# Prologue reordering across four engines, one packed bias load, early activation-table calls, regrouped row broadcasts, and a new order inside the vector engine's step

A Trainium2 kernel in raw Bass, reviewed for correctness before it was run.

## The reference

~~~python
import numpy as np
import jax
import jax.numpy as jnp
def _softmax(x, axis=-1):
    return jax.nn.softmax(x, axis=axis)
def _gelu(x):
    return jax.nn.gelu(x, approximate=True)
def _silu(x):
    return jax.nn.silu(x)
def _sigmoid(x):
    return jax.nn.sigmoid(x)
def _layernorm(x, axis=-1, eps=1e-05):
    m = jnp.mean(x, axis=axis, keepdims=True)
    v = jnp.var(x, axis=axis, keepdims=True)
    return (x - m) / jnp.sqrt(v + eps)
def _scatter_add(tgt, idx, src, axis=0):
    return tgt.at[idx].add(src)
def _segment_sum(src, seg, n):
    return jax.ops.segment_sum(src, seg, n)
kernel_name = 'mk_cond_resid_d2_seqx_r4_254f24'
def setup_inputs(seed: int=0):
    np.random.seed(seed)
    _w = jnp.asarray
    def _rec_inputs():
        import jax
        import jax.numpy as jnp
        _rk = jax.random.key(seed)
        x = 4.136e-05 + 0.9999 * jax.random.normal(jax.random.fold_in(_rk, 1), (32, 256, 256), jnp.float32)
        _lenS = 256 - jax.random.randint(jax.random.fold_in(_rk, 7), (32,), 0, max(1, 256 // 4) + 1, jnp.int32)
        _lenS2 = 256 - jax.random.randint(jax.random.fold_in(_rk, 8), (32,), 0, max(1, 256 // 4) + 1, jnp.int32)
        cond_1024 = -0.00499425 + 1.0058 * jax.random.normal(jax.random.fold_in(_rk, 11), (32, 256), jnp.float32)
        return (x, cond_1024)
    x, cond_1024 = _rec_inputs()
    def _L0_cond_setup():
        import jax, jax.numpy as jnp
        import numpy as np
        B, N, D, C = (32, 64, 256, 256)
        key = jax.random.key(seed)
        k1, k2, k3, k4 = jax.random.split(key, 4)
        scale = 1.0 / np.sqrt(D)
        return {'encoded_utterance': jax.random.normal(k1, (B, D), dtype=jnp.float32), 'element_embeddings': jax.random.normal(k2, (B, N, D), dtype=jnp.float32), 'weight_matrix': jax.random.normal(k3, (2 * D, C), dtype=jnp.float32) * scale, 'W_proj': jax.random.normal(k4, (D, D), dtype=jnp.float32) * scale, 'b_proj': jnp.zeros((D,), dtype=jnp.float32)}
    _L0_cond_all = _L0_cond_setup()
    _L0_cond_in = {k: v for k, v in _L0_cond_all.items() if k in ('weight_matrix', 'W_proj', 'b_proj')}
    del _L0_cond_all
    def _L1_cond_setup():
        import jax, jax.numpy as jnp
        import numpy as np
        D = 256
        key = jax.random.key(seed)
        ks = jax.random.split(key, 12)
        sc_in = 1.0 / np.sqrt(D)
        sc_in2 = 1.0 / np.sqrt(2 * D)
        inp = {'X1': jax.random.normal(ks[0], (8, D), dtype=jnp.float32), 'X2': jax.random.normal(ks[1], (8, 512, D), dtype=jnp.float32), 'Wq1': jax.random.normal(ks[2], (D, D), dtype=jnp.float32) * sc_in, 'bq1': jax.random.normal(ks[3], (D,), dtype=jnp.float32) * 0.01, 'Wq2': jax.random.normal(ks[4], (D, D), dtype=jnp.float32) * sc_in, 'bq2': jax.random.normal(ks[5], (D,), dtype=jnp.float32) * 0.01, 'Wk1': jax.random.normal(ks[6], (D, D), dtype=jnp.float32) * sc_in, 'bk1': jax.random.normal(ks[7], (D,), dtype=jnp.float32) * 0.01, 'Wk2': jax.random.normal(ks[8], (D, D), dtype=jnp.float32) * sc_in, 'bk2': jax.random.normal(ks[9], (D,), dtype=jnp.float32) * 0.01, 'Wv': jax.random.normal(ks[10], (2 * D, D), dtype=jnp.float32) * sc_in2, 'bv': jax.random.normal(ks[11], (D,), dtype=jnp.float32) * 0.01, 'alpha': jnp.float32(0.5)}
        return inp
    _L1_cond_all = _L1_cond_setup()
    _L1_cond_in = {k: v for k, v in _L1_cond_all.items() if k in ('Wq1', 'bq1', 'Wq2', 'bq2', 'Wk1', 'bk1', 'Wk2', 'bk2', 'Wv', 'bv', 'alpha')}
    del _L1_cond_all
    return {'x': x, 'cond_1024': cond_1024, 'L0_cond_weight_matrix': _L0_cond_in['weight_matrix'], 'L0_cond_W_proj': _L0_cond_in['W_proj'], 'L0_cond_b_proj': _L0_cond_in['b_proj'], 'L1_cond_Wq1': _L1_cond_in['Wq1'], 'L1_cond_bq1': _L1_cond_in['bq1'], 'L1_cond_Wq2': _L1_cond_in['Wq2'], 'L1_cond_bq2': _L1_cond_in['bq2'], 'L1_cond_Wk1': _L1_cond_in['Wk1'], 'L1_cond_bk1': _L1_cond_in['bk1'], 'L1_cond_Wk2': _L1_cond_in['Wk2'], 'L1_cond_bk2': _L1_cond_in['bk2'], 'L1_cond_Wv': _L1_cond_in['Wv'], 'L1_cond_bv': _L1_cond_in['bv'], 'L1_cond_alpha': _L1_cond_in['alpha']}
def reference(x, cond_1024, L0_cond_weight_matrix, L0_cond_W_proj, L0_cond_b_proj, L1_cond_Wq1, L1_cond_bq1, L1_cond_Wq2, L1_cond_bq2, L1_cond_Wk1, L1_cond_bk1, L1_cond_Wk2, L1_cond_bk2, L1_cond_Wv, L1_cond_bv, L1_cond_alpha):
    import jax
    import jax.numpy as jnp
    def _L0_cond_ref(encoded_utterance, element_embeddings, weight_matrix, W_proj, b_proj):
        import jax, jax.numpy as jnp
        import numpy as np
        B, N, D, C = (32, 64, 256, 256)
        u = jax.nn.gelu(encoded_utterance @ W_proj + b_proj, approximate=False)
        W_u, W_e = (weight_matrix[:D], weight_matrix[D:])
        logits = (u @ W_u)[:, None, :] + jnp.einsum('bnd,dc->bnc', element_embeddings, W_e)
        return logits
    def _L1_cond_ref(X1, X2, Wq1, bq1, Wq2, bq2, Wk1, bk1, Wk2, bk2, Wv, bv, alpha):
        import jax, jax.numpy as jnp
        import numpy as np
        D = 256
        B, S, Dm = X2.shape
        X1e = jnp.broadcast_to(X1[:, None, :], (B, S, Dm))
        X = jnp.concatenate([X1e, X2], axis=-1)
        Q1 = X1e @ Wq1 + bq1
        K1 = X1e @ Wk1 + bk1
        Q2 = X2 @ Wq2 + bq2
        K2 = X2 @ Wk2 + bk2
        V = X @ Wv + bv
        s = 1.0 / jnp.sqrt(jnp.float32(Dm))
        A1 = jnp.einsum('bqd,bkd->bqk', Q1, K1) * s
        A2 = jnp.einsum('bqd,bkd->bqk', Q2, K2) * s
        A = jax.nn.softmax(A2, axis=-1) - alpha * jax.nn.softmax(A1, axis=-1)
        return jnp.einsum('bqk,bkd->bqd', A, V)
    x = x + _L0_cond_ref(cond_1024, x, L0_cond_weight_matrix, L0_cond_W_proj, L0_cond_b_proj)
    x = x + _L1_cond_ref(cond_1024, x, L1_cond_Wq1, L1_cond_bq1, L1_cond_Wq2, L1_cond_bq2, L1_cond_Wk1, L1_cond_bk1, L1_cond_Wk2, L1_cond_bk2, L1_cond_Wv, L1_cond_bv, L1_cond_alpha)
    return x
_drawn_inputs = setup_inputs
def setup_inputs(seed=0):
    import zlib
    import numpy as np
    out = dict(_drawn_inputs(seed))
    spreads = {'L0_cond_b_proj': (0.0, 0.1)}
    factors = {'L1_cond_bq2': 24.952, 'L1_cond_bk2': 64.0, 'L1_cond_bv': 8.0}
    for name, (base, spread) in spreads.items():
        noise = np.random.default_rng([zlib.crc32(name.encode()), seed]).standard_normal(out[name].shape)
        drawn = base * np.exp(spread * noise) if base else spread * noise
        out[name] = jnp.asarray(drawn.astype(out[name].dtype))
    for name, factor in factors.items():
        out[name] = (out[name] * factor).astype(out[name].dtype)
    return out
~~~

## The kernel before

This version passed the check below.

~~~python
from contextlib import ExitStack
import concourse.bass as bass
from concourse import mybir
ALU = mybir.AluOpType
ACT = mybir.ActivationFunctionType
AX = mybir.AxisListType
F32 = mybir.dt.float32
F32R = mybir.dt.float32r
P = 128
def build(nc, x, cond, Wul, Wp, bp, Wq1, bq1, Wq2, bq2, Wk1, bk1, Wk2, bk2, Wv, bv, alpha, out):
    B, S, D = x.shape
    DT = D // P
    ST = S // P
    SCALE = float(D) ** -0.5
    assert DT == 2 and ST == 2 and B % 2 == 0 and B >= 6
    BIAS = {"bp": bp, "bq1": bq1, "bk1": bk1, "bq2": bq2, "bk2": bk2, "bv": bv}
    BROW = {n: i for i, n in enumerate(BIAS)}
    x_rows = x.rearrange("b (p t) d -> b p (t d)", t=ST)
    out_rows = out.rearrange("b (p t) d -> b p (t d)", t=ST)
    with ExitStack() as ctx:
        def sb(name, shape, dt=F32):
            return ctx.enter_context(nc.sbuf_tensor(name, shape, dt))
        def ps(name, shape):
            return ctx.enter_context(nc.psum_tensor(name, shape, F32))
        def sem(name):
            return ctx.enter_context(nc.semaphore(name))
        we_in = sb("we_in", [P, DT, D])
        wu_in = sb("wu_in", [P, DT, D])
        wp_in = sb("wp_in", [P, DT, D])
        wq1_in = sb("wq1_in", [P, DT, D])
        wk1_in = sb("wk1_in", [P, DT, D])
        wq2_in = sb("wq2_in", [P, DT, D])
        wk2_in = sb("wk2_in", [P, DT, D])
        wv_in = sb("wv_in", [P, 2, DT, D])
        cond_in = sb("cond_in", [B, D])
        bias_in = sb("bias_in", [len(BIAS), D])
        alpha_in = sb("alpha_in", [P, 1])
        ident = sb("ident", [P, P])
        eye = sb("eye", [P, DT, D])
        ones = sb("ones", [P, P])
        wT = sb("wT", [P, DT, D])
        w_nat = sb("w_nat", [P, DT, D])
        g1T = sb("g1T", [P, DT, D])
        g2T = sb("g2T", [P, DT, D])
        m_h = sb("m_h", [P, DT, D], F32R)
        m_l = sb("m_l", [P, DT, D], F32R)
        zw_h = sb("zw_h", [P, DT, 2 * D], F32R)
        zw_l = sb("zw_l", [P, DT, 2 * D], F32R)
        condT = sb("condT", [P, DT, B])
        biasT = sb("biasT", [P, DT, len(BIAS)])
        uT = sb("uT", [P, DT, B])
        rT = sb("rT", [P, DT, B])
        aT = sb("aT", [P, DT, B])
        kappaT = sb("kappaT", [P, DT, B])
        a_kappa = sb("a_kappa", [P, DT, B])
        gT = sb("gT", [P, B, DT])
        q1T = sb("q1T", [P, DT, B])
        q1_k1 = sb("q1_k1", [P, DT, B])
        cT = sb("cT", [P, DT, B])
        rowT = sb("rowT", [P, DT, B])
        w_row = sb("w_row", [B, D])
        row = sb("row", [B, D])
        rows_flat = sb("rows_flat", [33, B, D])
        row_all = sb("row_all", [P, B, D])
        w_all = sb("w_all", [P, B, D])
        a_kappa_col = sb("a_kappa_col", [P, B])
        a1_neg = sb("a1_neg", [P, B])
        a1_diff = sb("a1_diff", [P, B])
        a1_exp = sb("a1_exp", [P, B])
        a1_sum = sb("a1_sum", [P, B])
        a1_rec = sb("a1_rec", [P, B])
        alpha_p1 = sb("alpha_p1", [P, B])
        neg_alpha_p1 = sb("neg_alpha_p1", [P, B])
        a_row_sum = sb("a_row_sum", [P, B])
        x_nat = sb("x_nat", [P, 2, ST, D])
        x_h = sb("x_h", [P, 2, DT, S], F32R)
        x_l = sb("x_l", [P, 2, DT, S], F32R)
        t_h = sb("t_h", [P, DT, S], F32R)
        t_l = sb("t_l", [P, DT, S], F32R)
        v_h = sb("v_h", [P, ST, D], F32R)
        v_l = sb("v_l", [P, ST, D], F32R)
        x_w = sb("x_w", [P, ST, D])
        shift = sb("shift", [P, 2, ST])
        neg_max = sb("neg_max", [P, ST])
        neg_top = sb("neg_top", [P, ST])
        exp_bias = sb("exp_bias", [P, ST])
        e_nat = sb("e_nat", [P, ST, S])
        den = sb("den", [P, ST])
        r_den = sb("r_den", [P, ST])
        a_nat = sb("a_nat", [P, ST, S])
        a_h = sb("a_h", [P, ST, S], F32R)
        a_l = sb("a_l", [P, ST, S], F32R)
        o_sb = sb("o_sb", [P, 2, ST, D])
        xt_ps = ps("xt_ps", [P, DT, S])
        t_ps = ps("t_ps", [P, DT, S])
        s_ps = ps("s_ps", [P, ST, S])
        at_ps = ps("at_ps", [P, ST, S])
        vo_ps = ps("vo_ps", [P, 2, ST, 2 * D])
        ld = {n: sem("ld_" + n) for n in ("we", "wu", "wp", "wq1", "wk1", "wq2", "wk2", "wv", "cond", "bias", "alpha")}
        x_loaded = [sem("x_loaded0"), sem("x_loaded1")]
        eye_zero = sem("eye_zero")
        eye_made = sem("eye_made")
        ones_made = sem("ones_made")
        prep_pe = {n: sem("pe_" + n) for n in ("cond", "wT", "u", "rT", "g1", "g2", "a_kappa", "m", "z", "g", "w_row",
                                               "heads", "sums", "row")}
        prep_sb = {n: sem("sb_" + n) for n in ("cond", "wT", "wnat", "u", "rT", "g1", "g2", "a_kappa", "products", "mh", "ml",
                                               "zh", "zl", "wh", "wl", "g", "w_row", "q1", "heads", "a1_neg", "sums", "a1_exp",
                                               "a1_sum", "a1_rec", "alpha_p1", "p1_columns", "c_scaled", "rowT", "row")}
        w_moved = sem("w_moved")
        row_moved = sem("row_moved")
        w_spread = sem("w_spread")
        row_spread = sem("row_spread")
        xt_done, t_done, s_done, v_done, at_done, av_done = (sem(n) for n in ("xt_done", "t_done", "s_done", "v_done", "at_done", "av_done"))
        xh_done, th_done, e_done, a_done, vh_done, ah_done = (
            sem(n) for n in ("xh_done", "th_done", "e_done", "a_done", "vh_done", "ah_done"))
        xl_done, tl_done, shift_done, max_done, top_done, bias_done, rden_done, vl_done, al_done, o_done = (
            sem(n) for n in ("xl_done", "tl_done", "shift_done", "max_done", "top_done", "bias_done", "rden_done",
                             "vl_done", "al_done", "o_done"))
        o_stored = [sem("o_stored0"), sem("o_stored1")]
        wT_ps = vo_ps[:, 0, 0, :].rearrange("p (t n) -> p t n", t=DT)
        g1_ps = vo_ps[:, 0, 1, :].rearrange("p (t n) -> p t n", t=DT)
        g2_ps = vo_ps[:, 1, 0, :].rearrange("p (t n) -> p t n", t=DT)
        z_ps = vo_ps[:, 1, 1, :].rearrange("p (t n) -> p t n", t=DT)
        m_ps = t_ps
        def pieces(bank):
            flat = bank[:].rearrange("p t n -> p (t n)")
            return [flat[:, n:n + DT * B].rearrange("p (t b) -> p t b", t=DT) for n in range(0, flat.shape[1], DT * B)]
        u_ps, rT_ps, a_ps, kappa_ps, g_ps = pieces(s_ps)[:5]
        condT_ps, q1_ps, k1_ps, c_ps, sums_ps = pieces(at_ps)[:5]
        biasT_ps = pieces(at_ps)[5][:, :, 0:len(BIAS)]
        w_ps = at_ps[0:B, 0, :]
        row_ps = at_ps[0:B, 0, :]
        def one(i):
            return slice(i, i + 1) if isinstance(i, int) else bass.ds(i, 1)
        def bias_of(name, t):
            return biasT[:, t, BROW[name]:BROW[name] + 1]
        block = ctx.enter_context(nc.Block())
        RUNS = [(0, 4), (4, 18), (18, B)]
        @block.sync
        def _(sp):
            def weight(dst, src, name):
                sp.dma_start(dst, src.rearrange("(t p) n -> p t n", p=P)).then_inc(ld[name], 16)
            weight(we_in[:], Wul[D:2 * D, :], "we")
            weight(wp_in[:], Wp, "wp")
            weight(wq2_in[:], Wq2, "wq2")
            weight(wk2_in[:], Wk2, "wk2")
            weight(wu_in[:], Wul[0:D, :], "wu")
            for b in range(2):
                sp.dma_start(x_nat[:, b].rearrange("p t d -> p (t d)"), x_rows[b]).then_inc(x_loaded[b], 16)
            sp.dma_start(wv_in[:].rearrange("p h t n -> p (h t) n"), Wv.rearrange("(a p) n -> p a n", p=P)).then_inc(ld["wv"], 16)
            weight(wq1_in[:], Wq1, "wq1")
            weight(wk1_in[:], Wk1, "wk1")
            def load(j, slot):
                sp.wait_ge(xt_done, j - 1)
                sp.wait_ge(shift_done, j - 1)
                sp.dma_start(x_nat[:, slot].rearrange("p t d -> p (t d)"), x_rows[j]).then_inc(x_loaded[slot], 16)
            def store(j, slot):
                sp.wait_ge(o_done, j + 1)
                sp.dma_start(out_rows[j], o_sb[:, slot].rearrange("p t d -> p (t d)")).then_inc(o_stored[slot], 16)
            sp.wait_ge(prep_sb["w_row"], 1)
            sp.dma_start(rows_flat[32:33], w_row[:]).then_inc(w_moved, 16)
            load(2, 0)
            sp.wait_ge(prep_sb["row"], 1)
            sp.dma_start(rows_flat[0:1], row[:]).then_inc(row_moved, 16)
            load(3, 1)
            load(4, 0)
            store(0, 0)
            with sp.Fori(2, B - 4, 2) as i:
                for n in range(2):
                    load(i + (n + 3), (n + 1) % 2)
                    store(i + (n - 1), (n + 1) % 2)
            for i in range(B - 4, B):
                if i + 3 < B:
                    load(i + 3, (i + 1) % 2)
                store(i - 1, (i + 1) % 2)
            store(B - 1, 1)
            for slot in range(2):
                sp.wait_ge(o_stored[slot], 16 * (B // 2))
        @block.gpsimd
        def _(pool):
            nc.gpsimd.memset(ident[:], 0.0).then_inc(eye_zero, 1)
            pool.wait_ge(eye_zero, 1)
            nc.gpsimd.affine_select(out=ident[:], in_=ident[:], compare_op=ALU.not_equal, fill=1.0,
                                    base=0, pattern=[[-1, P]], channel_multiplier=1).then_inc(eye_made, 1)
            nc.gpsimd.memset(eye[:], 0.0).then_inc(eye_zero, 1)
            pool.wait_ge(eye_zero, 2)
            nc.gpsimd.affine_select(out=eye[:], in_=eye[:], compare_op=ALU.not_equal, fill=1.0,
                                    base=0, pattern=[[P, DT], [-1, D]], channel_multiplier=1).then_inc(eye_made, 1)
            nc.gpsimd.memset(ones[:], 1.0).then_inc(ones_made, 1)
            for n, (b0, b1) in enumerate(RUNS):
                if n == 0:
                    pool.wait_ge(w_moved, 16)
                nc.gpsimd.partition_broadcast(w_all[:, b0:b1, :], rows_flat[32:33, b0:b1, :]).then_inc(w_spread, 1)
                if n == 0:
                    pool.wait_ge(row_moved, 16)
                nc.gpsimd.partition_broadcast(row_all[:, b0:b1, :], rows_flat[0:1, b0:b1, :]).then_inc(row_spread, 1)
        @block.tensor
        def _(pe):
            mm = nc.tensor.matmul
            def weight_product(dst, lhs, rhs):
                for t in range(DT):
                    for c in range(DT):
                        last = mm(dst[:, t, :], lhs[:, c, t * P:(t + 1) * P], rhs[:, c, :], start=(c == 0), stop=(c == DT - 1))
                return last
            def vector_product(dst, terms):
                for t in range(DT):
                    steps = [(w[:, c, t * P:(t + 1) * P], vT[:, c, :]) for w, vT in terms for c in range(DT)]
                    for n, (w, vT) in enumerate(steps):
                        last = mm(dst[:, t, :], w, vT, start=(n == 0), stop=(n == len(steps) - 1))
                return last
            def x_transpose(j, slot):
                for d in range(DT):
                    for s in range(ST):
                        last = nc.tensor.transpose(xt_ps[:, d, s * P:(s + 1) * P], x_nat[:, slot, s, d * P:(d + 1) * P], ident[:])
                last.then_inc(xt_done, 1)
            pe.wait_ge(eye_made, 1)
            pe.wait_ge(ld["cond"], 16)
            for c in range(DT):
                nc.tensor.transpose(condT_ps[:, c, :], cond_in[:, c * P:(c + 1) * P], ident[0:B, 0:B])
            pe.wait_ge(ld["bias"], 16 * len(BIAS))
            for c in range(DT):
                last = nc.tensor.transpose(biasT_ps[:, c, :], bias_in[:, c * P:(c + 1) * P], ident[0:len(BIAS), 0:len(BIAS)])
            last.then_inc(prep_pe["cond"], 1)
            pe.wait_ge(ld["we"], 16)
            for c in range(DT):
                for e in range(DT):
                    last = nc.tensor.transpose(wT_ps[:, c, e * P:(e + 1) * P], we_in[:, e, c * P:(c + 1) * P], ident[:])
            last.then_inc(prep_pe["wT"], 1)
            pe.wait_ge(prep_sb["cond"], 1)
            pe.wait_ge(ld["wp"], 16)
            vector_product(u_ps, [(wp_in, condT)]).then_inc(prep_pe["u"], 1)
            pe.wait_ge(prep_sb["wT"], 1)
            pe.wait_ge(ld["wq2"], 16)
            weight_product(g1_ps, wq2_in, wT).then_inc(prep_pe["g1"], 1)
            pe.wait_ge(prep_sb["u"], 1)
            pe.wait_ge(ld["wu"], 16)
            vector_product(rT_ps, [(wu_in, uT)]).then_inc(prep_pe["rT"], 1)
            pe.wait_ge(ld["wk2"], 16)
            weight_product(g2_ps, wk2_in, wT).then_inc(prep_pe["g2"], 1)
            pe.wait_ge(x_loaded[0], 16)
            x_transpose(0, 0)
            pe.wait_ge(prep_sb["rT"], 1)
            vector_product(a_ps, [(wq2_in, rT)])
            vector_product(kappa_ps, [(wk2_in, rT)]).then_inc(prep_pe["a_kappa"], 1)
            pe.wait_ge(prep_sb["g1"], 1)
            pe.wait_ge(prep_sb["g2"], 1)
            weight_product(m_ps, g1T, g2T).then_inc(prep_pe["m"], 1)
            pe.wait_ge(prep_sb["a_kappa"], 1)
            for c in range(DT):
                last = mm(w_ps, kappaT[:, c, :], g1T[:, c, :], start=(c == 0), stop=(c == DT - 1))
            last.then_inc(prep_pe["w_row"], 1)
            vector_product(g_ps, [(g2T, aT)]).then_inc(prep_pe["g"], 1)
            pe.wait_ge(ld["wv"], 16)
            weight_product(z_ps, wT, wv_in[:, 1]).then_inc(prep_pe["z"], 1)
            def split_product(dst, l_h, l_l, r_h, r_l, first=True):
                steps = [(l, r, c) for c in range(2) for l, r in ((l_h, r_h), (l_h, r_l), (l_l, r_h))]
                for n, (l, r, c) in enumerate(steps):
                    last = mm(dst, l(c), r(c), start=(first and n == 0), stop=(n == len(steps) - 1), skip_group_check=True)
                return last
            def queries(slot):
                for e in range(DT):
                    c0 = slice(e * P, (e + 1) * P)
                    last = split_product(t_ps[:, e, :], lambda c: m_h[:, c, c0], lambda c: m_l[:, c, c0],
                                         lambda c: x_h[:, slot, c, :], lambda c: x_l[:, slot, c, :])
                last.then_inc(t_done, 1)
            def scores(slot):
                for s in range(ST):
                    c0 = slice(s * P, (s + 1) * P)
                    last = split_product(s_ps[:, s, :], lambda c: t_h[:, c, c0], lambda c: t_l[:, c, c0],
                                         lambda c: x_h[:, slot, c, :], lambda c: x_l[:, slot, c, :])
                last.then_inc(s_done, 1)
            def values(slot, s):
                c0 = slice(s * P, (s + 1) * P)
                return split_product(vo_ps[:, slot, s, :], lambda c: x_h[:, slot, c, c0], lambda c: x_l[:, slot, c, c0],
                                     lambda c: zw_h[:, c, :], lambda c: zw_l[:, c, :])
            def mix(slot):
                for s in range(ST):
                    c0 = slice(s * P, (s + 1) * P)
                    last = split_product(vo_ps[:, slot, s, D:2 * D], lambda c: a_h[:, c, c0], lambda c: a_l[:, c, c0],
                                         lambda c: v_h[:, c, :], lambda c: v_l[:, c, :], first=False)
                last.then_inc(av_done, 1)
            def a_transpose():
                for k in range(ST):
                    for s in range(ST):
                        last = nc.tensor.transpose(at_ps[:, k, s * P:(s + 1) * P], a_nat[:, s, k * P:(k + 1) * P], ident[:])
                last.then_inc(at_done, 1)
            def step(i, slot, skip=()):
                other = 1 - slot
                pe.wait_ge(tl_done, i + 1)
                scores(slot)
                if "o" not in skip:
                    pe.wait_ge(o_done, i - 1)
                values(slot, 0)
                if "t" not in skip:
                    pe.wait_ge(xl_done, i + 2)
                    queries(other)
                pe.wait_ge(vl_done, i)
                pe.wait_ge(al_done, i)
                mix(other)
                values(slot, 1).then_inc(v_done, 1)
                pe.wait_ge(a_done, i + 1)
                a_transpose()
                if "xt" not in skip:
                    pe.wait_ge(x_loaded[slot], (i - slot) * 8 + 32)
                    x_transpose(i + 2, slot)
            pe.wait_ge(prep_sb["mh"], 1)
            pe.wait_ge(prep_sb["ml"], 1)
            pe.wait_ge(xl_done, 1)
            queries(0)
            pe.wait_ge(x_loaded[1], 16)
            x_transpose(1, 1)
            pe.wait_ge(prep_sb["w_row"], 1)
            pe.wait_ge(ld["wq1"], 16)
            vector_product(q1_ps, [(wq1_in, condT)])
            pe.wait_ge(ld["wk1"], 16)
            vector_product(k1_ps, [(wk1_in, condT)])
            vector_product(c_ps, [(wv_in[:, 0], condT), (wv_in[:, 1], rT)]).then_inc(prep_pe["heads"], 1)
            pe.wait_ge(prep_sb["g"], 1)
            pe.wait_ge(tl_done, 1)
            scores(0)
            pe.wait_ge(ones_made, 1)
            pe.wait_ge(prep_sb["products"], 1)
            pe.wait_ge(prep_sb["heads"], 1)
            for n, products in enumerate((a_kappa, q1_k1)):
                for c in range(DT):
                    last = mm(sums_ps[:, n, :], ones[:], products[:, c, :], start=(c == 0), stop=(c == DT - 1))
            last.then_inc(prep_pe["sums"], 1)
            for n in ("zh", "zl", "wh", "wl"):
                pe.wait_ge(prep_sb[n], 1)
            values(0, 0)
            pe.wait_ge(xl_done, 2)
            queries(1)
            values(0, 1).then_inc(v_done, 1)
            pe.wait_ge(prep_sb["rowT"], 1)
            for c in range(DT):
                last = nc.tensor.transpose(row_ps[:, c * P:(c + 1) * P], rowT[:, c, :], ident[:])
            last.then_inc(prep_pe["row"], 1)
            pe.wait_ge(prep_sb["row"], 1)
            pe.wait_ge(a_done, 1)
            a_transpose()
            pe.wait_ge(x_loaded[0], 32)
            x_transpose(2, 0)
            step(1, 1, ("o",))
            with pe.Fori(2, B - 2, 2) as i:
                step(i, 0)
                step(i + 1, 1)
            step(B - 2, 0, ("xt",))
            step(B - 1, 1, ("xt", "t"))
            pe.wait_ge(vl_done, B)
            pe.wait_ge(al_done, B)
            mix(1)
        @block.scalar
        def _(act):
            copy, activation = nc.scalar.copy, nc.scalar.activation
            act.dma_start(cond_in[:], cond).then_inc(ld["cond"], 16)
            for n, b in BIAS.items():
                act.dma_start(bias_in[BROW[n]:BROW[n] + 1, :], b.rearrange("(a n) -> a n", a=1)).then_inc(ld["bias"], 16)
            act.dma_start(alpha_in[:], alpha.rearrange("(a n) -> a n", a=1).to_broadcast([P, 1])).then_inc(ld["alpha"], 16)
            act.wait_ge(prep_pe["cond"], 1)
            copy(biasT[:], biasT_ps)
            copy(condT[:], condT_ps).then_inc(prep_sb["cond"], 1)
            act.wait_ge(prep_pe["u"], 1)
            act.wait_ge(prep_sb["cond"], 1)
            for t in range(DT):
                last = activation(uT[:, t, :], u_ps[:, t, :], ACT.Gelu, bias=bias_of("bp", t))
            last.then_inc(prep_sb["u"], 1)
            act.wait_ge(prep_sb["wnat"], 1)
            copy(zw_h[:, :, D:2 * D], w_nat[:]).then_inc(prep_sb["wh"], 1)
            act.wait_ge(prep_pe["g2"], 1)
            copy(g2T[:], g2_ps).then_inc(prep_sb["g2"], 1)
            def x_high(slot):
                copy(x_h[:, slot], xt_ps[:]).then_inc(xh_done, 1)
            def t_high(i):
                act.wait_ge(t_done, i + 1)
                for e in range(DT):
                    last = activation(t_h[:, e, :], t_ps[:, e, :], ACT.Identity, bias=gT[:, i, e:e + 1])
                last.then_inc(th_done, 1)
            def exponent(i):
                act.wait_ge(bias_done, i + 1)
                for s in range(ST):
                    last = activation(e_nat[:, s, :], s_ps[:, s, :], ACT.Exp, bias=exp_bias[:, s:s + 1],
                                      accum_out=den[:, s:s + 1])
                last.then_inc(e_done, 1)
            def normalise(i):
                act.wait_ge(rden_done, i + 1)
                for s in range(ST):
                    last = activation(a_nat[:, s, :], e_nat[:, s, :], ACT.Identity, bias=neg_alpha_p1[:, one(i)],
                                      scale=r_den[:, s:s + 1])
                last.then_inc(a_done, 1)
            act.wait_ge(xt_done, 1)
            x_high(0)
            act.wait_ge(prep_pe["m"], 1)
            copy(m_h[:], m_ps[:]).then_inc(prep_sb["mh"], 1)
            act.wait_ge(prep_pe["w_row"], 1)
            copy(w_row[:], w_ps).then_inc(prep_sb["w_row"], 1)
            act.wait_ge(prep_pe["z"], 1)
            copy(zw_h[:, :, 0:D], z_ps).then_inc(prep_sb["zh"], 1)
            act.wait_ge(prep_sb["g"], 1)
            t_high(0)
            act.wait_ge(xt_done, 2)
            x_high(1)
            act.wait_ge(prep_sb["sums"], 1)
            activation(a1_exp[:], a1_diff[:], ACT.Exp).then_inc(prep_sb["a1_exp"], 1)
            exponent(0)
            act.wait_ge(prep_sb["p1_columns"], 1)
            normalise(0)
            t_high(1)
            def step(i, slot, skip=()):
                act.wait_ge(at_done, i)
                copy(a_h[:], at_ps[:]).then_inc(ah_done, 1)
                if "x" not in skip:
                    act.wait_ge(xt_done, i + 2)
                    x_high(1 - slot)
                act.wait_ge(v_done, i)
                copy(v_h[:], vo_ps[:, 1 - slot, :, 0:D]).then_inc(vh_done, 1)
                exponent(i)
                normalise(i)
                if "x" not in skip:
                    t_high(i + 1)
            step(1, 1)
            with act.Fori(2, B - 2, 2) as i:
                step(i, 0)
                step(i + 1, 1)
            step(B - 2, 0)
            step(B - 1, 1, ("x",))
            act.wait_ge(at_done, B)
            copy(a_h[:], at_ps[:]).then_inc(ah_done, 1)
            act.wait_ge(v_done, B)
            copy(v_h[:], vo_ps[:, 1, :, 0:D]).then_inc(vh_done, 1)
        @block.vector
        def _(dve):
            tt, ts, stt = nc.vector.tensor_tensor, nc.vector.tensor_scalar, nc.vector.scalar_tensor_tensor
            def low(dst, src, high):
                return tt(dst, src, high.bitcast(F32), ALU.subtract)
            def x_low(i, slot):
                dve.wait_ge(xh_done, i + 1)
                low(x_l[:, slot], xt_ps[:], x_h[:, slot]).then_inc(xl_done, 1)
            def t_low(i):
                dve.wait_ge(th_done, i + 1)
                for e in range(DT):
                    last = stt(out=t_l[:, e, :], in0=t_ps[:, e, :], scalar=gT[:, i, e:e + 1],
                               in1=t_h[:, e, :].bitcast(F32), op0=ALU.add, op1=ALU.subtract)
                last.then_inc(tl_done, 1)
            def a_low(i):
                dve.wait_ge(ah_done, i + 1)
                low(a_l[:], at_ps[:], a_h[:]).then_inc(al_done, 1)
            def v_low(i, slot):
                dve.wait_ge(vh_done, i + 1)
                low(v_l[:], vo_ps[:, slot, :, 0:D], v_h[:]).then_inc(vl_done, 1)
            def shifts(i, slot):
                dve.wait_ge(x_loaded[slot], (i - slot) * 8 + 16)
                for s in range(ST):
                    last = stt(out=x_w[:, s, :], in0=x_nat[:, slot, s, :], scalar=1.0, in1=w_all[:, one(i), :].rearrange("p o n -> p (o n)"),
                               op0=ALU.mult, op1=ALU.mult, accum_out=shift[:, slot, s:s + 1])
                last.then_inc(shift_done, 1)
            def maximum(i):
                dve.wait_ge(s_done, i + 1)
                nc.vector.tensor_reduce(neg_max[:], s_ps[:], AX.X, ALU.max, negate=True).then_inc(max_done, 1)
            def exponent_bias(i, slot):
                dve.wait_ge(shift_done, i + 1)
                dve.wait_ge(max_done, i + 1)
                stt(out=neg_top[:], in0=neg_max[:], scalar=a_kappa_col[:, one(i)], in1=shift[:, slot, :],
                    op0=ALU.subtract, op1=ALU.subtract).then_inc(top_done, 1)
                dve.wait_ge(top_done, i + 1)
                stt(out=exp_bias[:], in0=neg_top[:], scalar=a_kappa_col[:, one(i)], in1=shift[:, slot, :],
                    op0=ALU.add, op1=ALU.add).then_inc(bias_done, 1)
            def denominator(i):
                dve.wait_ge(e_done, i + 1)
                nc.vector.reciprocal(r_den[:], den[:]).then_inc(rden_done, 1)
            def output(j, slot, wait=True):
                dve.wait_ge(av_done, j + 1)
                if wait:
                    dve.wait_ge(o_stored[slot], (j - slot) * 8)
                tt(o_sb[:, slot], vo_ps[:, slot, :, D:2 * D], row_all[:, one(j), :].to_broadcast([P, ST, D]),
                   ALU.add).then_inc(o_done, 1)
            dve.wait_ge(eye_made, 2)
            dve.wait_ge(prep_pe["wT"], 1)
            tt(wT[:], wT_ps, eye[:], ALU.add).then_inc(prep_sb["wT"], 1)
            tt(w_nat[:], we_in[:], eye[:], ALU.add).then_inc(prep_sb["wnat"], 1)
            dve.wait_ge(prep_pe["g1"], 1)
            ts(g1T[:], g1_ps, SCALE, None, ALU.mult).then_inc(prep_sb["g1"], 1)
            dve.wait_ge(prep_pe["rT"], 1)
            nc.vector.tensor_copy(rT[:], rT_ps).then_inc(prep_sb["rT"], 1)
            dve.wait_ge(prep_sb["wh"], 1)
            low(zw_l[:, :, D:2 * D], w_nat[:], zw_h[:, :, D:2 * D]).then_inc(prep_sb["wl"], 1)
            dve.wait_ge(prep_pe["a_kappa"], 1)
            dve.wait_ge(prep_sb["cond"], 1)
            for t in range(DT):
                ts(aT[:, t, :], a_ps[:, t, :], bias_of("bq2", t), SCALE, ALU.add, ALU.mult)
                last = ts(kappaT[:, t, :], kappa_ps[:, t, :], bias_of("bk2", t), None, ALU.add)
            last.then_inc(prep_sb["a_kappa"], 1)
            x_low(0, 0)
            dve.wait_ge(prep_sb["a_kappa"], 1)
            tt(a_kappa[:], aT[:], kappaT[:], ALU.mult).then_inc(prep_sb["products"], 1)
            dve.wait_ge(prep_sb["mh"], 1)
            low(m_l[:], m_ps[:], m_h[:]).then_inc(prep_sb["ml"], 1)
            dve.wait_ge(prep_pe["g"], 1)
            nc.vector.tensor_copy(gT[:].rearrange("p b t -> p t b"), g_ps).then_inc(prep_sb["g"], 1)
            dve.wait_ge(prep_sb["zh"], 1)
            low(zw_l[:, :, 0:D], z_ps, zw_h[:, :, 0:D]).then_inc(prep_sb["zl"], 1)
            t_low(0)
            dve.wait_ge(prep_pe["heads"], 1)
            for t in range(DT):
                last = ts(q1T[:, t, :], q1_ps[:, t, :], bias_of("bq1", t), None, ALU.add)
            last.then_inc(prep_sb["q1"], 1)
            for t in range(DT):
                ts(cT[:, t, :], c_ps[:, t, :], bias_of("bv", t), None, ALU.add)
            dve.wait_ge(prep_sb["q1"], 1)
            for t in range(DT):
                last = stt(out=q1_k1[:, t, :], in0=k1_ps[:, t, :], scalar=bias_of("bk1", t), in1=q1T[:, t, :],
                           op0=ALU.add, op1=ALU.mult)
            last.then_inc(prep_sb["heads"], 1)
            x_low(1, 1)
            maximum(0)
            dve.wait_ge(prep_pe["sums"], 1)
            nc.vector.tensor_copy(a_kappa_col[:], sums_ps[:, 0, :])
            ts(a1_neg[:], sums_ps[:, 1, :], -SCALE, None, ALU.mult).then_inc(prep_sb["a1_neg"], 1)
            dve.wait_ge(prep_sb["a1_neg"], 1)
            stt(out=a1_diff[:], in0=sums_ps[:, 1, :], scalar=SCALE, in1=a1_neg[:], op0=ALU.mult, op1=ALU.add)\
                .then_inc(prep_sb["sums"], 1)
            dve.wait_ge(w_spread, 1)
            shifts(0, 0)
            exponent_bias(0, 0)
            dve.wait_ge(prep_sb["a1_exp"], 1)
            ts(a1_sum[:], a1_exp[:], float(S), None, ALU.mult).then_inc(prep_sb["a1_sum"], 1)
            dve.wait_ge(prep_sb["a1_sum"], 1)
            nc.vector.reciprocal(a1_rec[:], a1_sum[:]).then_inc(prep_sb["a1_rec"], 1)
            dve.wait_ge(prep_sb["a1_rec"], 1)
            dve.wait_ge(ld["alpha"], 16)
            stt(out=alpha_p1[:], in0=a1_exp[:], scalar=alpha_in[:], in1=a1_rec[:], op0=ALU.mult, op1=ALU.mult)\
                .then_inc(prep_sb["alpha_p1"], 1)
            dve.wait_ge(prep_sb["alpha_p1"], 1)
            ts(neg_alpha_p1[:], alpha_p1[:], -1.0, None, ALU.mult)
            ts(a_row_sum[:], alpha_p1[:], -float(S), 1.0, ALU.mult, ALU.add).then_inc(prep_sb["p1_columns"], 1)
            denominator(0)
            dve.wait_ge(prep_sb["p1_columns"], 1)
            for t in range(DT):
                last = tt(cT[:, t, :], cT[:, t, :], a_row_sum[:], ALU.mult)
            last.then_inc(prep_sb["c_scaled"], 1)
            dve.wait_ge(prep_sb["c_scaled"], 1)
            tt(rowT[:], cT[:], rT[:], ALU.add).then_inc(prep_sb["rowT"], 1)
            dve.wait_ge(prep_pe["row"], 1)
            nc.vector.tensor_copy(row[:], row_ps).then_inc(prep_sb["row"], 1)
            t_low(1)
            shifts(1, 1)
            def step(i, slot, skip=()):
                a_low(i - 1)
                if "x" not in skip:
                    x_low(i + 1, 1 - slot)
                maximum(i)
                exponent_bias(i, slot)
                v_low(i - 1, 1 - slot)
                denominator(i)
                if "x" not in skip:
                    t_low(i + 1)
                    shifts(i + 1, 1 - slot)
                output(i - 1, 1 - slot, "first" not in skip)
            dve.wait_ge(row_spread, 1)
            step(1, 1, ("first",))
            step(2, 0, ("first",))
            dve.wait_ge(w_spread, len(RUNS))
            step(3, 1)
            dve.wait_ge(row_spread, len(RUNS))
            with dve.Fori(4, B - 2, 2) as i:
                step(i, 0)
                step(i + 1, 1)
            step(B - 2, 0)
            step(B - 1, 1, ("x",))
            a_low(B - 1)
            v_low(B - 1, 1)
            output(B - 1, 1)
_INS = ["x", "cond_1024", "L0_cond_weight_matrix", "L0_cond_W_proj", "L0_cond_b_proj", "L1_cond_Wq1", "L1_cond_bq1",
        "L1_cond_Wq2", "L1_cond_bq2", "L1_cond_Wk1", "L1_cond_bk1", "L1_cond_Wk2", "L1_cond_bk2", "L1_cond_Wv",
        "L1_cond_bv", "L1_cond_alpha"]
def kernel(**inputs):
    import numpy as _np
    import concourse.bacc as _bacc
    from concourse import mybir as _mybir
    from concourse.bass_utils import run_bass_kernel_spmd as _run
    nc = _bacc.Bacc("TRN2", target_bir_lowering=False, num_devices=1)
    arrays, args = {}, []
    for name in _INS:
        a = _np.ascontiguousarray(inputs[name])
        arrays[f"in_{name}"] = a
        args.append(nc.dram_tensor(f"in_{name}", a.shape, _mybir.dt.from_np(a.dtype), kind="ExternalInput").ap())
    out = nc.dram_tensor("out_0", arrays["in_x"].shape, _mybir.dt.float32, kind="ExternalOutput").ap()
    build(nc, *args, out)
    r = _run(nc, [arrays], core_ids=[0])
    return r.results[0]["out_0"]
~~~

## The change

The change shortens the critical path of a hand-synchronised kernel. The six bias vectors are stacked on the host and loaded by one DMA. Two dummy activations make the Gelu and Exp tables load while ScalarE would otherwise be idle. The first queries and scores move ahead of the value-weight and head products respectively, and the broadcasts of `w` no longer wait behind the output row. In each VectorE step the output of the previous batch is now written before the low part of the next queries.

~~~diff
--- before.py
+++ after.py
@@ -6,16 +6,15 @@
 AX = mybir.AxisListType
 F32 = mybir.dt.float32
 F32R = mybir.dt.float32r
 P = 128
-def build(nc, x, cond, Wul, Wp, bp, Wq1, bq1, Wq2, bq2, Wk1, bk1, Wk2, bk2, Wv, bv, alpha, out):
+def build(nc, x, cond, Wul, Wp, Wq1, Wq2, Wk1, Wk2, Wv, alpha, biases, out):
     B, S, D = x.shape
     DT = D // P
     ST = S // P
     SCALE = float(D) ** -0.5
     assert DT == 2 and ST == 2 and B % 2 == 0 and B >= 6
-    BIAS = {"bp": bp, "bq1": bq1, "bk1": bk1, "bq2": bq2, "bk2": bk2, "bv": bv}
-    BROW = {n: i for i, n in enumerate(BIAS)}
+    BROW = {n: i for i, n in enumerate(("bp", "bq1", "bk1", "bq2", "bk2", "bv"))}
     x_rows = x.rearrange("b (p t) d -> b p (t d)", t=ST)
     out_rows = out.rearrange("b (p t) d -> b p (t d)", t=ST)
     with ExitStack() as ctx:
         def sb(name, shape, dt=F32):
@@ -32,9 +31,9 @@
         wq2_in = sb("wq2_in", [P, DT, D])
         wk2_in = sb("wk2_in", [P, DT, D])
         wv_in = sb("wv_in", [P, 2, DT, D])
         cond_in = sb("cond_in", [B, D])
-        bias_in = sb("bias_in", [len(BIAS), D])
+        bias_in = sb("bias_in", [len(BROW), D])
         alpha_in = sb("alpha_in", [P, 1])
         ident = sb("ident", [P, P])
         eye = sb("eye", [P, DT, D])
         ones = sb("ones", [P, P])
@@ -46,9 +45,10 @@
         m_l = sb("m_l", [P, DT, D], F32R)
         zw_h = sb("zw_h", [P, DT, 2 * D], F32R)
         zw_l = sb("zw_l", [P, DT, 2 * D], F32R)
         condT = sb("condT", [P, DT, B])
-        biasT = sb("biasT", [P, DT, len(BIAS)])
+        warm = sb("warm", [P, 2])
+        biasT = sb("biasT", [P, DT, len(BROW)])
         uT = sb("uT", [P, DT, B])
         rT = sb("rT", [P, DT, B])
         aT = sb("aT", [P, DT, B])
         kappaT = sb("kappaT", [P, DT, B])
@@ -126,9 +126,9 @@
             flat = bank[:].rearrange("p t n -> p (t n)")
             return [flat[:, n:n + DT * B].rearrange("p (t b) -> p t b", t=DT) for n in range(0, flat.shape[1], DT * B)]
         u_ps, rT_ps, a_ps, kappa_ps, g_ps = pieces(s_ps)[:5]
         condT_ps, q1_ps, k1_ps, c_ps, sums_ps = pieces(at_ps)[:5]
-        biasT_ps = pieces(at_ps)[5][:, :, 0:len(BIAS)]
+        biasT_ps = pieces(at_ps)[5][:, :, 0:len(BROW)]
         w_ps = at_ps[0:B, 0, :]
         row_ps = at_ps[0:B, 0, :]
         def one(i):
             return slice(i, i + 1) if isinstance(i, int) else bass.ds(i, 1)
@@ -186,14 +186,13 @@
             pool.wait_ge(eye_zero, 2)
             nc.gpsimd.affine_select(out=eye[:], in_=eye[:], compare_op=ALU.not_equal, fill=1.0,
                                     base=0, pattern=[[P, DT], [-1, D]], channel_multiplier=1).then_inc(eye_made, 1)
             nc.gpsimd.memset(ones[:], 1.0).then_inc(ones_made, 1)
-            for n, (b0, b1) in enumerate(RUNS):
-                if n == 0:
-                    pool.wait_ge(w_moved, 16)
+            pool.wait_ge(w_moved, 16)
+            for b0, b1 in RUNS:
                 nc.gpsimd.partition_broadcast(w_all[:, b0:b1, :], rows_flat[32:33, b0:b1, :]).then_inc(w_spread, 1)
-                if n == 0:
-                    pool.wait_ge(row_moved, 16)
+            pool.wait_ge(row_moved, 16)
+            for b0, b1 in RUNS:
                 nc.gpsimd.partition_broadcast(row_all[:, b0:b1, :], rows_flat[0:1, b0:b1, :]).then_inc(row_spread, 1)
         @block.tensor
         def _(pe):
             mm = nc.tensor.matmul
@@ -216,11 +215,11 @@
             pe.wait_ge(eye_made, 1)
             pe.wait_ge(ld["cond"], 16)
             for c in range(DT):
                 nc.tensor.transpose(condT_ps[:, c, :], cond_in[:, c * P:(c + 1) * P], ident[0:B, 0:B])
-            pe.wait_ge(ld["bias"], 16 * len(BIAS))
+            pe.wait_ge(ld["bias"], 16)
             for c in range(DT):
-                last = nc.tensor.transpose(biasT_ps[:, c, :], bias_in[:, c * P:(c + 1) * P], ident[0:len(BIAS), 0:len(BIAS)])
+                last = nc.tensor.transpose(biasT_ps[:, c, :], bias_in[:, c * P:(c + 1) * P], ident[0:len(BROW), 0:len(BROW)])
             last.then_inc(prep_pe["cond"], 1)
             pe.wait_ge(ld["we"], 16)
             for c in range(DT):
                 for e in range(DT):
@@ -249,10 +248,8 @@
             for c in range(DT):
                 last = mm(w_ps, kappaT[:, c, :], g1T[:, c, :], start=(c == 0), stop=(c == DT - 1))
             last.then_inc(prep_pe["w_row"], 1)
             vector_product(g_ps, [(g2T, aT)]).then_inc(prep_pe["g"], 1)
-            pe.wait_ge(ld["wv"], 16)
-            weight_product(z_ps, wT, wv_in[:, 1]).then_inc(prep_pe["z"], 1)
             def split_product(dst, l_h, l_l, r_h, r_l, first=True):
                 steps = [(l, r, c) for c in range(2) for l, r in ((l_h, r_h), (l_h, r_l), (l_l, r_h))]
                 for n, (l, r, c) in enumerate(steps):
                     last = mm(dst, l(c), r(c), start=(first and n == 0), stop=(n == len(steps) - 1), skip_group_check=True)
@@ -283,42 +280,44 @@
                 for k in range(ST):
                     for s in range(ST):
                         last = nc.tensor.transpose(at_ps[:, k, s * P:(s + 1) * P], a_nat[:, s, k * P:(k + 1) * P], ident[:])
                 last.then_inc(at_done, 1)
-            def step(i, slot, skip=()):
+            def step(i, slot, but=()):
                 other = 1 - slot
                 pe.wait_ge(tl_done, i + 1)
                 scores(slot)
-                if "o" not in skip:
+                if "o" not in but:
                     pe.wait_ge(o_done, i - 1)
                 values(slot, 0)
-                if "t" not in skip:
+                if "t" not in but:
                     pe.wait_ge(xl_done, i + 2)
                     queries(other)
                 pe.wait_ge(vl_done, i)
                 pe.wait_ge(al_done, i)
                 mix(other)
                 values(slot, 1).then_inc(v_done, 1)
                 pe.wait_ge(a_done, i + 1)
                 a_transpose()
-                if "xt" not in skip:
+                if "xt" not in but:
                     pe.wait_ge(x_loaded[slot], (i - slot) * 8 + 32)
                     x_transpose(i + 2, slot)
             pe.wait_ge(prep_sb["mh"], 1)
             pe.wait_ge(prep_sb["ml"], 1)
             pe.wait_ge(xl_done, 1)
             queries(0)
             pe.wait_ge(x_loaded[1], 16)
             x_transpose(1, 1)
+            pe.wait_ge(ld["wv"], 16)
+            weight_product(z_ps, wT, wv_in[:, 1]).then_inc(prep_pe["z"], 1)
+            pe.wait_ge(prep_sb["g"], 1)
+            pe.wait_ge(tl_done, 1)
+            scores(0)
             pe.wait_ge(prep_sb["w_row"], 1)
             pe.wait_ge(ld["wq1"], 16)
             vector_product(q1_ps, [(wq1_in, condT)])
             pe.wait_ge(ld["wk1"], 16)
             vector_product(k1_ps, [(wk1_in, condT)])
             vector_product(c_ps, [(wv_in[:, 0], condT), (wv_in[:, 1], rT)]).then_inc(prep_pe["heads"], 1)
-            pe.wait_ge(prep_sb["g"], 1)
-            pe.wait_ge(tl_done, 1)
-            scores(0)
             pe.wait_ge(ones_made, 1)
             pe.wait_ge(prep_sb["products"], 1)
             pe.wait_ge(prep_sb["heads"], 1)
             for n, products in enumerate((a_kappa, q1_k1)):
@@ -352,19 +351,21 @@
         @block.scalar
         def _(act):
             copy, activation = nc.scalar.copy, nc.scalar.activation
             act.dma_start(cond_in[:], cond).then_inc(ld["cond"], 16)
-            for n, b in BIAS.items():
-                act.dma_start(bias_in[BROW[n]:BROW[n] + 1, :], b.rearrange("(a n) -> a n", a=1)).then_inc(ld["bias"], 16)
+            act.dma_start(bias_in[:], biases).then_inc(ld["bias"], 16)
             act.dma_start(alpha_in[:], alpha.rearrange("(a n) -> a n", a=1).to_broadcast([P, 1])).then_inc(ld["alpha"], 16)
+            act.wait_ge(eye_made, 1)
+            activation(warm[:, 0:1], ident[:, 0:1], ACT.Gelu)
             act.wait_ge(prep_pe["cond"], 1)
             copy(biasT[:], biasT_ps)
             copy(condT[:], condT_ps).then_inc(prep_sb["cond"], 1)
             act.wait_ge(prep_pe["u"], 1)
             act.wait_ge(prep_sb["cond"], 1)
             for t in range(DT):
                 last = activation(uT[:, t, :], u_ps[:, t, :], ACT.Gelu, bias=bias_of("bp", t))
             last.then_inc(prep_sb["u"], 1)
+            activation(warm[:, 1:2], ident[:, 0:1], ACT.Exp)
             act.wait_ge(prep_sb["wnat"], 1)
             copy(zw_h[:, :, D:2 * D], w_nat[:]).then_inc(prep_sb["wh"], 1)
             act.wait_ge(prep_pe["g2"], 1)
             copy(g2T[:], g2_ps).then_inc(prep_sb["g2"], 1)
@@ -392,31 +393,31 @@
             act.wait_ge(prep_pe["m"], 1)
             copy(m_h[:], m_ps[:]).then_inc(prep_sb["mh"], 1)
             act.wait_ge(prep_pe["w_row"], 1)
             copy(w_row[:], w_ps).then_inc(prep_sb["w_row"], 1)
-            act.wait_ge(prep_pe["z"], 1)
-            copy(zw_h[:, :, 0:D], z_ps).then_inc(prep_sb["zh"], 1)
             act.wait_ge(prep_sb["g"], 1)
             t_high(0)
             act.wait_ge(xt_done, 2)
             x_high(1)
+            act.wait_ge(prep_pe["z"], 1)
+            copy(zw_h[:, :, 0:D], z_ps).then_inc(prep_sb["zh"], 1)
             act.wait_ge(prep_sb["sums"], 1)
             activation(a1_exp[:], a1_diff[:], ACT.Exp).then_inc(prep_sb["a1_exp"], 1)
             exponent(0)
             act.wait_ge(prep_sb["p1_columns"], 1)
             normalise(0)
             t_high(1)
-            def step(i, slot, skip=()):
+            def step(i, slot, but=()):
                 act.wait_ge(at_done, i)
                 copy(a_h[:], at_ps[:]).then_inc(ah_done, 1)
-                if "x" not in skip:
+                if "x" not in but:
                     act.wait_ge(xt_done, i + 2)
                     x_high(1 - slot)
                 act.wait_ge(v_done, i)
                 copy(v_h[:], vo_ps[:, 1 - slot, :, 0:D]).then_inc(vh_done, 1)
                 exponent(i)
                 normalise(i)
-                if "x" not in skip:
+                if "x" not in but:
                     t_high(i + 1)
             step(1, 1)
             with act.Fori(2, B - 2, 2) as i:
                 step(i, 0)
@@ -495,11 +496,15 @@
             dve.wait_ge(prep_sb["mh"], 1)
             low(m_l[:], m_ps[:], m_h[:]).then_inc(prep_sb["ml"], 1)
             dve.wait_ge(prep_pe["g"], 1)
             nc.vector.tensor_copy(gT[:].rearrange("p b t -> p t b"), g_ps).then_inc(prep_sb["g"], 1)
+            t_low(0)
+            x_low(1, 1)
             dve.wait_ge(prep_sb["zh"], 1)
             low(zw_l[:, :, 0:D], z_ps, zw_h[:, :, 0:D]).then_inc(prep_sb["zl"], 1)
-            t_low(0)
+            dve.wait_ge(w_spread, 1)
+            shifts(0, 0)
+            maximum(0)
             dve.wait_ge(prep_pe["heads"], 1)
             for t in range(DT):
                 last = ts(q1T[:, t, :], q1_ps[:, t, :], bias_of("bq1", t), None, ALU.add)
             last.then_inc(prep_sb["q1"], 1)
@@ -509,18 +514,14 @@
             for t in range(DT):
                 last = stt(out=q1_k1[:, t, :], in0=k1_ps[:, t, :], scalar=bias_of("bk1", t), in1=q1T[:, t, :],
                            op0=ALU.add, op1=ALU.mult)
             last.then_inc(prep_sb["heads"], 1)
-            x_low(1, 1)
-            maximum(0)
             dve.wait_ge(prep_pe["sums"], 1)
             nc.vector.tensor_copy(a_kappa_col[:], sums_ps[:, 0, :])
             ts(a1_neg[:], sums_ps[:, 1, :], -SCALE, None, ALU.mult).then_inc(prep_sb["a1_neg"], 1)
             dve.wait_ge(prep_sb["a1_neg"], 1)
             stt(out=a1_diff[:], in0=sums_ps[:, 1, :], scalar=SCALE, in1=a1_neg[:], op0=ALU.mult, op1=ALU.add)\
                 .then_inc(prep_sb["sums"], 1)
-            dve.wait_ge(w_spread, 1)
-            shifts(0, 0)
             exponent_bias(0, 0)
             dve.wait_ge(prep_sb["a1_exp"], 1)
             ts(a1_sum[:], a1_exp[:], float(S), None, ALU.mult).then_inc(prep_sb["a1_sum"], 1)
             dve.wait_ge(prep_sb["a1_sum"], 1)
@@ -542,22 +543,24 @@
             dve.wait_ge(prep_pe["row"], 1)
             nc.vector.tensor_copy(row[:], row_ps).then_inc(prep_sb["row"], 1)
             t_low(1)
             shifts(1, 1)
-            def step(i, slot, skip=()):
+            def step(i, slot, but=()):
                 a_low(i - 1)
-                if "x" not in skip:
+                if "x" not in but:
                     x_low(i + 1, 1 - slot)
                 maximum(i)
                 exponent_bias(i, slot)
                 v_low(i - 1, 1 - slot)
                 denominator(i)
-                if "x" not in skip:
+                if "x" not in but:
+                    shifts(i + 1, 1 - slot)
+                if "row" in but:
+                    dve.wait_ge(row_spread, 1)
+                output(i - 1, 1 - slot, "first" not in but)
+                if "x" not in but:
                     t_low(i + 1)
-                    shifts(i + 1, 1 - slot)
-                output(i - 1, 1 - slot, "first" not in skip)
-            dve.wait_ge(row_spread, 1)
-            step(1, 1, ("first",))
+            step(1, 1, ("first", "row"))
             step(2, 0, ("first",))
             dve.wait_ge(w_spread, len(RUNS))
             step(3, 1)
             dve.wait_ge(row_spread, len(RUNS))
@@ -568,20 +571,22 @@
             step(B - 1, 1, ("x",))
             a_low(B - 1)
             v_low(B - 1, 1)
             output(B - 1, 1)
-_INS = ["x", "cond_1024", "L0_cond_weight_matrix", "L0_cond_W_proj", "L0_cond_b_proj", "L1_cond_Wq1", "L1_cond_bq1",
-        "L1_cond_Wq2", "L1_cond_bq2", "L1_cond_Wk1", "L1_cond_bk1", "L1_cond_Wk2", "L1_cond_bk2", "L1_cond_Wv",
-        "L1_cond_bv", "L1_cond_alpha"]
+_INS = ["x", "cond_1024", "L0_cond_weight_matrix", "L0_cond_W_proj", "L1_cond_Wq1", "L1_cond_Wq2", "L1_cond_Wk1",
+        "L1_cond_Wk2", "L1_cond_Wv", "L1_cond_alpha"]
+_BIASES = ["L0_cond_b_proj", "L1_cond_bq1", "L1_cond_bk1", "L1_cond_bq2", "L1_cond_bk2", "L1_cond_bv"]
 def kernel(**inputs):
     import numpy as _np
     import concourse.bacc as _bacc
     from concourse import mybir as _mybir
     from concourse.bass_utils import run_bass_kernel_spmd as _run
     nc = _bacc.Bacc("TRN2", target_bir_lowering=False, num_devices=1)
     arrays, args = {}, []
-    for name in _INS:
-        a = _np.ascontiguousarray(inputs[name])
+    laid_out = {name: inputs[name] for name in _INS}
+    laid_out["biases"] = _np.stack([_np.asarray(inputs[name]) for name in _BIASES])
+    for name, a in laid_out.items():
+        a = _np.ascontiguousarray(a)
         arrays[f"in_{name}"] = a
         args.append(nc.dram_tensor(f"in_{name}", a.shape, _mybir.dt.from_np(a.dtype), kind="ExternalInput").ap())
     out = nc.dram_tensor("out_0", arrays["in_x"].shape, _mybir.dt.float32, kind="ExternalOutput").ap()
     build(nc, *args, out)
~~~

## The check

The check is the build for the chip, then a run in the instruction-level simulator with its race detector on. The run must end, and the outputs must be finite and agree with the reference within bounds. The ways it can end:

A. it passes
B. a data race: two accesses to the same memory (SBUF, PSUM or DRAM) that nothing orders, a PSUM bank conflict among them
C. a semaphore race: a wait that different increments can meet, or an increment or clear that is not ordered with a wait and can change what the wait sees
D. deadlock or hang: instructions wait on each other for ever, whether the build finds the cycle, the simulator stops, or the run times out
E. NaN or inf turns up in an output or on the way
F. wrong values: finite, but they differ from the reference by more than the check allows
G. a read of memory that was never written or still holds another tile's data, or an access out of bounds
H. the build refuses the kernel: no space, an operand or instruction that the hardware rules do not allow, or a check of the builder such as low-precision accumulation
I. the chip stops the program with an error

## The review, before the run

**Packed biases.** `_BIASES` lists bp, bq1, bk1, bq2, bk2, bv, the same order as the `BROW` tuple. The order of `_INS` plus "biases" matches the new `build` signature. One DMA adds 16 to `ld["bias"]`, and the PE waits for 16. `alpha` still becomes shape (1,) through `ascontiguousarray`. Safe.

**Warm activations.** They read `ident[:, 0:1]` after `act.wait_ge(eye_made, 1)`, and nothing writes `ident` later. They write separate columns of `warm`, which nobody reads. An activation without an explicit bias was already used for `a1_exp`. `warm` adds 8 bytes per partition to roughly 180 KiB. Safe.

**PE prologue, bank by bank.**
- `t_ps`: `queries(0)` follows the `mh` and `ml` waits. `queries(1)` follows `tl_done` 1.
- `xt_ps`: `x_transpose(1,1)` follows `xl_done` 1. `x_transpose(2,0)` follows `xl_done` 2.
- `s_ps`: `scores(0)` waits for `prep_sb["g"]`, the last read of the small pieces. `scores(1)` comes after `a_done` 1, so `maximum(0)` and `exponent(0)` are finished.
- `at_ps`: the head products still wait for `prep_sb["w_row"]`. The sums wait for `prep_sb["heads"]`, the row transposes for `rowT`, and `a_transpose` for `row`.
- `vo_ps[:,1,1]`: `z_ps` is read by ScalarE (`zh`) and then VectorE (`zl`). Both are awaited before `values(0,0)`, long before `values(1,1)` reuses the bank.

Moving whole products between banks does not disturb the written-bits that `mix` relies on with `first=False`.

**Prologue deadlock.** ScalarE runs `w_row`, `t_high(0)`, `x_high(1)`, `zh`. VectorE runs `gT`, `t_low(0)`, `x_low(1,1)`, `zl`, `shifts(0,0)`, `maximum(0)`, heads. The PE issues `queries(0)`, `x_transpose(1,1)`, `z`, `scores(0)`, heads. Each wait is met by something earlier in these lists. `shifts(0,0)` needs `w_spread` 1, which needs only the `w_row` copy, its DMA and the first broadcast; none depends on the heads. `exponent_bias(0,0)` still reads `a_kappa_col` after the `a1_neg` wait, which follows that write.

**Steady step on VectorE.** `output(i-1)` now precedes `t_low(i+1)`. It needs `av_done >= i`, from `mix` in PE step i. That `mix` needs `tl_done` i+1, `xl_done` i+2, `vl_done` i and `al_done` i, all produced earlier. It does not need `tl_done` i+2, so no cycle forms. The other wait is the store of batch i-3, which sits behind `load(i+1)`. That load needs `shift_done` i, from step i-2.

Overwriting `t_l` is safe because `th_done` i+2 follows `t_done` i+2, which follows `scores(i)` on the PE. `values(slot, 0)` still waits for `o_done` before it overwrites an output bank. The final step skips both `shifts` and `t_low`, so `tl_done` and `shift_done` end at B.

**Broadcast counts.** Steps 1 and 2 shift batches 2 and 3, inside the first run (0,4). `w_spread` 3 is awaited before step 3 shifts batch 4. `row_spread` 1 is awaited before output 0. Outputs 1 and 2 lie in the same run, and `row_spread` 3 precedes the loop. GPSIMD waits for `row_moved` after all `w` runs; SP issues that DMA after `prep_sb["row"]`, which needs only `w_spread` 1.

**Least trusted place.** Broadcasts 2 and 3 of `rows_flat[32:33]` were formerly behind `row_moved`. Now nothing orders them against the DMA into `rows_flat[0:1]`. The two use partitions 32 and 0 of one tensor, so no byte is shared. Only a detector that ignored partitions, or a broadcast that reads beyond its operand, would report it. The `w_all` writes to batches 4..31 also overlap VectorE reads of batches 0..3, at disjoint columns.

**Numerics.** No product, split or accumulation order inside a group changes, so values should equal the earlier version's.

Chances: A 92%, B 3%, C 1%, D 1.5%, E 0.3%, F 0.7%, G 0.5%, H 0.8%, I 0.2%.
Forecast: A

## The result

The version passed the check.

## Which parts matter

Each of these was run through the same check:

- the change without its part at lines 287 to 320 (from `def step(i, slot, skip=()):`) of the kernel before: deadlocked ("DeadlockException: Deadlock detected! / simulate(): machine quiescent with 31 timeline(s) still parked — deadlock: /   core 0 I-1145: parked on DeviceAcquire { device: Engine { engine: Pool, component: WAIT_STAGE }, role: OTHER, parts: DeviceParts { mask: 65535, mode: 0 } }")

## Why

**The moved `z` product.** In the new PE stream, `weight_product(z_ps, wT, wv_in[:, 1]).then_inc(prep_pe["z"], 1)` follows `x_transpose(1, 1)` and precedes `scores(0)`. That line is the only increment of `prep_pe["z"]`. ScalarE waits for it after `x_high(1)`. VectorE then waits for `prep_sb["zh"]` after `x_low(1, 1)`. What precedes those waits does not need `z`, so the chain ends.

**The left-out run.** The part from line 287 contains the new home of `z`. Deleting `z` from its old place, just after the `g_ps` product, is a separate hunk. Without the part, no `z` product remains, nor any wait for `ld["wv"]`. By count from the code:
- ScalarE parks at `act.wait_ge(prep_pe["z"], 1)`.
- VectorE parks at `dve.wait_ge(prep_sb["zh"], 1)`, ahead of `shifts(0, 0)`, `maximum(0)` and the heads.
- The PE runs the old order through `scores(0)` and parks at `pe.wait_ge(prep_sb["heads"], 1)`.
- SP has sent `w_row` and parks in `load(2, 0)` on `shift_done`, so it never sends `row`.
- GPSIMD stops at `pool.wait_ge(row_moved, 16)`.

The printed message names only a Pool acquisition, which fits the last item. The run shows that the deletion and the insertion belong together. It does not show that the new order is needed.

**Scores before heads.** VectorE now runs `maximum(0)` before it makes `prep_sb["heads"]`. The PE issues `scores(0)` before its wait for `prep_sb["heads"]`, so `s_done` arrives. Had `scores(0)` been placed after that wait, the PE would wait for the heads and VectorE for `s_done`, for ever (not run).

**The load of `wv`.** `pe.wait_ge(ld["wv"], 16)` moved with `z` and still precedes the `c_ps` product, which reads both halves of `wv_in`. Moving the pair below the heads would have let `c_ps` read `wv_in` with no wait for `ld["wv"]` before it.

**Banks in the prologue.** `scores(0)` overwrites the small pieces of `s_ps` only after `pe.wait_ge(prep_sb["g"], 1)`, the last of their reads. The head products overwrite `w_ps` in `at_ps` only after `pe.wait_ge(prep_sb["w_row"], 1)`.

**The vector step.** `output(i - 1)` waits for `av_done` i. PE step i issues that `mix` after waiting for `tl_done` i+1, `xl_done` i+2 (not in the last step), `vl_done` i, `al_done` i and, from step 2, `o_done` i-1. VectorE has produced all of these before `output`, the first and the last in step i-1 (for i = 1, `tl_done` 2 in the prologue). The moved `t_low(i + 1)` gives `tl_done` i+2, which only PE step i+1 needs. The store awaited by `output(i - 1)` is that of batch i-3. In all but the last step it sits behind `load(i + 1)`, which needs `shift_done` i, from step i-2.

**Broadcasts.** All three `w` runs now precede the wait for `row_moved`. `w_spread` 1 covers batches 0 to 3, and the wait for `len(RUNS)` stands before step 3, which shifts batch 4. `but` with "row" puts `row_spread` 1 before output 0. Runs 2 and 3 of `w` may overlap the DMA into `rows_flat[0:1]`. They read partition 32 while the DMA writes partition 0, and the passing run raised no race.

**Biases and warm calls.** `_BIASES` and `BROW` share one order. One DMA adds 16 and the wait is 16; keeping the old wait of 96 would have hung the PE (not run). The warm calls write a tile that nothing reads.

The evidence does not settle whether any of this is faster.

## On a chip

The pass leaves open the time gained: the Trainium skill's SBUF page says GpSimd and VectorE share a port pair that can fully block one of them, and the regrouped broadcasts may now overlap different VectorE work. Whether the two warm activations really hide the table loads rests on where those loads are placed; no run here shows it.

## The review in hindsight

The forecast of A was right. The deciding step was the list of each engine's prologue in order, with `z` third on the PE ahead of `scores(0)` and the heads; the left-out run removes that entry with its wait for `wv`, puts `scores(0)` back behind the head products, and deadlocks. The closure of `output(i-1)` before `t_low(i+1)` by the counts that `mix` needs is also sound, though the review leaves out `o_done` i-1, which step i-1 has already produced.

Two statements are loose. "Moving whole products between banks" is inaccurate: `z_ps` keeps its bank, and only its place in the PE's order changed. The statement that the row DMA "needs only `w_spread` 1" is true only of the broadcast counts. `prep_sb["row"]` also follows the heads, the sums and the `alpha_p1` chain, and SP reaches that DMA only after `load(2, 0)`. Neither changes the result.

The place named as least trusted, `rows_flat`, drew no report.

## What to carry to other kernels

When a producer is moved within a hand-synchronised stream, count that its increment still occurs as often as its waits expect, and check that nothing the producer's engine must pass first lies behind those waits: here the deletion without the insertion parked the kernel for ever. List each engine's waits in code order and check that each is met by an increment, on another list or earlier on its own, that does not itself depend on that wait. Check also that a load wait which travels with the moved code still precedes every other reader of that buffer that relies on it.
